# A change to a kernel

A Trainium2 kernel in raw Bass. Each change is traced through the code before it is run; then its result is given, and at the end why.

## The inputs

From the reference program:

~~~python
kernel_name = 'mk_prb_d2_jaxref_r8_f5b2c4'
~~~

The reference program's inputs, by name, type and shape:

~~~text
L0_attn_x: float32 [16, 256, 128]
L0_attn_Wq: float32 [128, 128]
L0_attn_Wk: float32 [128, 128]
L0_attn_Wv: float32 [128, 128]
L0_attn_Wo: float32 [128, 128]
L0_ffn_Wg: float32 [128, 8]
L0_ffn_bg: float32 [8]
L0_ffn_W1: float32 [8, 128, 512]
L0_ffn_b1: float32 [8, 512]
L0_ffn_W2: float32 [8, 512, 128]
L0_ffn_b2: float32 [8, 128]
L1_attn_w_qkv: float32 [128, 384]
L1_attn_w_proj: float32 [128, 128]
L1_attn_b_proj: float32 [128]
L1_ffn_W_r: float32 [128, 128]
L1_ffn_W_k: float32 [128, 128]
L1_ffn_W_v: float32 [128, 128]
L1_ffn_mu_r: float32 [128]
L1_ffn_mu_k: float32 [128]
~~~

## The kernel

This version passes the check below. Parts that the changes do not touch are left out, as marked.

~~~python
from contextlib import ExitStack
import numpy as np
import concourse.bass as bass
from concourse import mybir
P = 128
D = 128
H, DH = 16, 8
B, T = 16, 256
TOK = B * T
NT = TOK // P
GT = 4
NG = NT // GT
NE, HID, TOPK = 8, 512, 2
NC = HID // P
NS = TOK * TOPK // P + NE - 1
EPS_LN, EPS_DEN, EPS_GATE = 1e-5, 1e-6, 1e-8
BIG = 3.0e38
# ... lines 18 to 24 stand in the diff
    _at += _n
NCONST = _at
def constant_table():
    c = np.zeros((P, NCONST), np.float32)
    row, col = np.arange(P)[:, None], np.arange(P)[None, :]
    def put(name, a):
        lo, hi = CONSTS[name]
        c[:, lo:hi] = a
    put("ident", row == col)
# ... lines 34 to 40 stand in the diff
    ang = (np.arange(T, dtype=np.float32)[:, None] * inv[None, :].astype(np.float32)).astype(np.float32)
    cos, sin = np.cos(ang), np.sin(ang)
    cos = np.tile(np.concatenate([cos, cos], 1), (1, 2 * H))
    sin = np.tile(np.concatenate([sin, -sin], 1), (1, 2 * H))
    put("cos", cos.reshape(2, P, 2 * D).transpose(1, 0, 2).reshape(P, -1))
    put("sin", sin.reshape(2, P, 2 * D).transpose(1, 0, 2).reshape(P, -1))
    put("first", NE - np.arange(NE))
    put("tile_no", 1 + np.arange(NT))
    put("pair_no", 2 * row + np.arange(TOPK))
    put("slot_row", TOK * TOPK + 256 + row + P * np.arange(NS))
    return c
def build(nc, x_in, Wq, Wk, Wv, Wo, Wg, bg, W1, b1, W2, b2, w_qkv, w_proj, b_proj, W_r, W_k, W_v,
# ... lines 53 to 55 left out
    ds = bass.ds
    st = ExitStack()
    def sbuf(name, shape, dt=f32):
        return st.enter_context(nc.sbuf_tensor(name, shape, dt))
    def sem(name):
        return st.enter_context(nc.semaphore(name))
# ... lines 62 to 64 left out
    def const(name):
        lo, hi = CONSTS[name]
        return cst[:, lo:hi]
    ident = const("ident")
    x_sb = sbuf("x_sb", [P, NT, D])
    xn = [sbuf(f"xn{p}", [P, GT, D]) for p in range(2)]
# ... lines 71 to 76 left out
    wT = sbuf("wT", [P, 7, P])
    wg_sb = sbuf("wg_sb", [P, NE])
    wqkv2 = sbuf("wqkv2", [P, 3 * D])
    wproj = sbuf("wproj", [P, D])
    mu = sbuf("mu", [P, 2])
# ... lines 82 to 86 left out
    bias3 = sbuf("bias3", [3, NBIAS], bf16)
    ones_bf = sbuf("ones_bf", [P, P], bf16)
# ... lines 89 to 91 left out
    mv = [sbuf(f"mv{p}", [P, GT, 2]) for p in range(2)]
    ve = [sbuf(f"ve{p}", [P, GT]) for p in range(2)]
    rstd = [sbuf(f"rstd{p}", [P, GT]) for p in range(2)]
    mhalf = sbuf("mhalf", [P, GT])
    eps_ln = sbuf("eps_ln", [P, GT])
# ... lines 97 to 127 left out
    hid = [sbuf(f"hid{n}", [P, HID]) for n in range(2)]
    hidT = [sbuf(f"hidT{n}", [P, NC, P]) for n in range(2)]
    outer = [sbuf(f"outer{r}", [P, H * DH * DH])[:, :] for r in range(2)]
    cq = sbuf("cq", [P, H * DH * DH])[:, :]
    att = sbuf("att", [P, 5, D])
# ... lines 133 to 141 stand in the diff
    bias_in, bias_split, bias_rows = sem("bias_in"), sem("bias_split"), sem("bias_rows")
    small_ready, pool_const = sem("small_ready"), sem("pool_const")
    ln_stats, ln_mv, ve_ready, rstd_ready = sem("ln_stats"), sem("ln_mv"), sem("ve_ready"), sem("rstd_ready")
    xn_ready, xT_ps, xT_ready = sem("xn_ready"), sem("xT_ps"), sem("xT_ready")
    xn_saved = [sem("xn_saved0"), sem("xn_saved1")]
    lg_ps, lg_ready, qkv_ps, qkv_raw = sem("lg_ps"), sem("lg_ready"), sem("qkv_ps"), sem("qkv_raw")
    route, gate_in, gate_exp = sem("route"), sem("gate_in"), sem("gate_exp")
    rank_in, rank_ps = sem("rank_in"), sem("rank_ps")
    hot_half = sem("hot_half")
    hot_ready, tab_ps, exp_ready, idx_ready = sem("hot_ready"), sem("tab_ps"), sem("exp_ready"), sem("idx_ready")
    sine_ready, cosine_ready, rot_ready, phi_parts, phi_ready = (
        sem("sine_ready"), sem("cosine_ready"), sem("rot_ready"), sem("phi_parts"), sem("phi_ready"))
    xg_in = [sem(f"xg_in{n}") for n in range(NX)]
    xgT_ps, xgT_ready, up_ps, gelu_ready = sem("xgT_ps"), sem("xgT_ready"), sem("up_ps"), sem("gelu_ready")
    hT_ps, hT_ready, down_ps, ye_ready = sem("hT_ps"), sem("hT_ready"), sem("down_ps"), sem("ye_ready")
    ye_out = [sem(f"ye_out{n}") for n in range(NX)]
    outer_ready, cum_ps, cq_ready, num_ready, y_ready = (
        sem("outer_ready"), sem("cum_ps"), sem("cq_ready"), sem("num_ready"), sem("y_ready"))
    den_ready, rden_ready, yT_ps, yT_ready, o_ps, o_ready, x_attn = (
        sem("den_ready"), sem("rden_ready"), sem("yT_ps"), sem("yT_ready"), sem("o_ps"), sem("o_ready"), sem("x_attn"))
    ITS = NG // 2
    def after_first(it):
        return not (isinstance(it, int) and it == 0)
# ... lines 165 to 167 left out
    def stats1_vector(v, g, p):
        for k in range(GT):
            last = nc.vector.bn_stats(stats[p][:, k, :], x_sb[:, ds(g * GT + k, 1), :])
        last.then_inc(ln_stats, 1)
        wait_alone(v, ln_stats, g + 1)
        for k in range(GT):
            last = nc.vector.bn_aggr(mv[p][:, k, :], stats[p][:, k, :])
        last.then_inc(ln_mv, 1)
    def norm1_vector(v, g, p):
        v.wait_ge(rstd_ready, g + 1)
        if not (isinstance(g, int) and g < 2):
            v.wait_ge(xT_ps, g - 1)
            v.wait_ge(xn_saved[p], (g // 2) * 16)
        for k in range(GT):
            last = nc.vector.tensor_scalar(xn[p][:, k, :], x_sb[:, ds(g * GT + k, 1), :].rearrange("p a d -> p (a d)"),
                                           mv[p][:, k, 0:1], rstd[p][:, k:k + 1], ALU.subtract, ALU.mult)
        last.then_inc(xn_ready, 1)
    def rstd_pool(pool, g, p):
        pool.wait_ge(ln_mv, g + 1)
        nc.gpsimd.tensor_tensor(ve[p][:, :], mv[p][:, :, 1], eps_ln[:, :], ALU.add).then_inc(ve_ready, 1)
        pool.wait_ge(ve_ready, g + 1)
        nc.gpsimd.tensor_tensor(rstd[p][:, :], ve[p][:, :], mhalf[:, :], ALU.pow).then_inc(rstd_ready, 1)
    def xT_tensor(pe, g, p):
        pe.wait_ge(xn_ready, g + 1)
        if not (isinstance(g, int) and g < 2):
            pe.wait_ge(xT_ready, g - 1)
        for k in range(GT):
            last = nc.tensor.transpose(ps[p][:, k * P:(k + 1) * P], xn[p][:, k, :], ident)
        last.then_inc(xT_ps, 1)
    def project1_tensor(pe, g, p):
        pe.wait_ge(xT_ready, g + 1)
        if not (isinstance(g, int) and g < 2):
# ... lines 200 to 210 left out
    def xT_scalar(act, g, p):
# ... lines 212 to 214 left out
        nc.scalar.copy(xT[p][:, :, :].rearrange("p a b -> p (a b)"), ps[p]).then_inc(xT_ready, 1)
# ... lines 216 to 223 left out
    def ahead_by_one(eng, first, then, between=None):
# ... lines 225 to 248 left out
    def xg_transpose(pe, base, s, shared=None):
# ... lines 250 to 256 left out
        nc.tensor.transpose(ps[6][:, 0:P], xg[n][:, :], ident).then_inc(xgT_ps, 1)
# ... lines 258 to 286 left out
    def out_copy(act, base, s):
# ... lines 288 to 291 left out
        nc.scalar.copy(ye[n][:, :], ps[7][:, 0:D]).then_inc(ye_ready, 1)
    def xgT_copy(act, base, s):
# ... lines 294 to 297 left out
        nc.scalar.copy(xgT[p][:, :], ps[6][:, 0:P]).then_inc(xgT_ready, 1)
# ... lines 299 to 304 left out
    def hidT_copy(act, base, s):
# ... lines 306 to 309 left out
        nc.scalar.copy(hidT[p][:, :, :].rearrange("p a b -> p (a b)"), ps[5]).then_inc(hT_ready, 1)
    def expert_scalar(act, base, s, last=NS, between=None):
# ... lines 312 to 323 left out
    def sine(pool, b, p):
# ... lines 325 to 328 left out
        nc.gpsimd.tensor_tensor(rot_e[p][:, :].rearrange("p (t c) -> p t c", t=2), tiles_of(b),
                                const("sin").rearrange("p (t c) -> p t c", t=2), ALU.mult).then_inc(sine_ready, 1)
    def rotary(v, b, p):
        if not (isinstance(b, int) and b < 2):
            v.wait_ge(phi_ready, b - 1)
        nc.vector.tensor_tensor(rot[p][:, :].rearrange("p (t c) -> p t c", t=2), tiles_of(b),
                                const("cos").rearrange("p (t c) -> p t c", t=2), ALU.mult).then_inc(cosine_ready, 1)
# ... lines 336 to 342 left out
    def exp_relu(act, b, p):
        act.wait_ge(rot_ready, b + 1)
        nc.scalar.activation(rot_e[p][:, :], rot[p][:, :], ACT.Exp)
        nc.scalar.activation(rot[p][:, :], rot[p][:, :], ACT.Relu).then_inc(phi_parts, 1)
    def phi(v, b, p):
        v.wait_ge(phi_parts, b + 1)
        nc.vector.scalar_tensor_tensor(out=tiles_of(b), in0=rot_e[p][:, :].rearrange("p (t c) -> p t c", t=2), scalar=1.0,
                                       in1=rot[p][:, :].rearrange("p (t c) -> p t c", t=2),
                                       op0=ALU.min, op1=ALU.add).then_inc(phi_ready, 1)
    def attn_outer(v, b, r):
# ... lines 353 to 359 left out
        nc.vector.tensor_tensor(outer[r].rearrange("p (h d e) -> p h d e", d=DH, e=DH),
                                k.unsqueeze(3).broadcast_to([P, H, DH, DH]),
                                vv.unsqueeze(2).broadcast_to([P, H, DH, DH]), ALU.mult).then_inc(outer_ready, 1)
    def attn_cumsum(pe, b, r):
        i = b * 2 + r
        pe.wait_ge(outer_ready, i + 1)
        if not (isinstance(i, int) and i == 0):
            pe.wait_ge(cq_ready, i * 2)
        for half in range(2):
            cols = slice(half * 512, half * 512 + 512)
            nc.tensor.matmul(ps[half], const("tri_incl"), outer[r][:, cols], start=True, stop=(r == 0))
            if r:
                nc.tensor.matmul(ps[half], const("ones"), outer[0][:, cols], start=False, stop=True)
        last = nc.tensor.matmul(ps[2][:, 0:D], const("tri_incl"), qkv3[:, ds(i, 1), D:2 * D],
                                start=True, stop=(r == 0))
        if r:
            last = nc.tensor.matmul(ps[2][:, 0:D], const("ones"), qkv3[:, ds(i - 1, 1), D:2 * D],
                                    start=False, stop=True)
        last.then_inc(cum_ps, 1)
    def attn_apply(v, b, r):
        i = b * 2 + r
        q = qkv3[:, ds(i, 1), 0:D].rearrange("p a c -> p (a c)")
        v.wait_ge(cum_ps, i + 1)
        nc.vector.tensor_tensor(cqk, ps[2][:, 0:D], q, ALU.mult).then_inc(cq_ready, 1)
        for half in range(2):
            last = nc.vector.tensor_tensor(
                cq[:, half * 512:half * 512 + 512].rearrange("p (c e) -> p c e", e=DH),
                ps[half].rearrange("p (c e) -> p c e", e=DH),
                qkv3[:, ds(i, 1), half * 64:half * 64 + 64].rearrange("p a c -> p (a c)").unsqueeze(2).broadcast_to([P, 64, DH]),
                ALU.mult)
        last.then_inc(cq_ready, 1)
    def attn_divide(v, i):
        v.wait_ge(cq_ready, i * 2 + 1)
        nc.vector.tensor_reduce(den, cqk.rearrange("p (h d) -> p h d", d=DH), AX.X, ALU.add).then_inc(den_ready, 1)
# ... lines 394 to 396 left out
        nc.vector.reciprocal(rden, den).then_inc(rden_ready, 1)
        v.wait_ge(cq_ready, i * 2 + 2)
        nc.vector.tensor_reduce(num.rearrange("p (h e) -> p h e", e=DH),
                                cq.rearrange("p (h d e) -> p h e d", d=DH, e=DH), AX.X, ALU.add).then_inc(num_ready, 1)
        v.wait_ge(num_ready, i + 1)
        v.wait_ge(rden_ready, i + 1)
        if not (isinstance(i, int) and i == 0):
            v.wait_ge(yT_ps, i)
        nc.vector.tensor_tensor(y_tok.rearrange("p (h e) -> p h e", e=DH), num.rearrange("p (h e) -> p h e", e=DH),
                                rden.unsqueeze(2).broadcast_to([P, H, DH]), ALU.mult).then_inc(y_ready, 1)
    def attn_transpose(pe, i, j):
        pe.wait_ge(y_ready, i + 1)
        pe.wait_ge(xgT_ready, j)
        nc.tensor.transpose(ps[6][:, P:2 * P], y_tok, ident).then_inc(yT_ps, 1)
    def attn_project(pe, i, j):
        pe.wait_ge(yT_ready, i + 1)
        pe.wait_ge(ye_ready, j)
        nc.tensor.matmul(ps[7][:, 0:D], yT0, wT[:, 3, :], start=True, stop=True).then_inc(o_ps, 1)
    def attn_yT(act, i):
        act.wait_ge(yT_ps, i + 1)
        if not (isinstance(i, int) and i == 0):
            act.wait_ge(o_ps, i)
        nc.scalar.copy(yT0, ps[6][:, P:2 * P]).then_inc(yT_ready, 1)
    def attn_o(act, i):
        act.wait_ge(o_ps, i + 1)
        if not (isinstance(i, int) and i == 0):
            act.wait_ge(x_attn, i)
        nc.scalar.copy(o_tok, ps[7][:, 0:D]).then_inc(o_ready, 1)
    def attn_add(pool, i):
        pool.wait_ge(o_ready, i + 1)
        nc.gpsimd.tensor_tensor(x_sb[:, i, :], o_tok, x_sb[:, i, :], ALU.add).then_inc(x_attn, 1)
    at = [0]
    def view(n):
# ... lines 430 to 449 stand in the diff
        sem("x1_ready"), sem("ln2_stats"), sem("ln2_mv"), sem("ve2_ready"), sem("rstd2_ready"))
    x1_part = sem("x1_part")
    xn2_ready, xT2_ps, xT2_ready, mu_x, mixed = sem("xn2_ready"), sem("xT2_ps"), sem("xT2_ready"), sem("mu_x"), sem("mixed")
# ... lines 453 to 475 stand in the diff
                last = nc.vector.scalar_tensor_tensor(
                    out=xi, in0=ymoe[p][:, (n * TOPK + k) * D:(n * TOPK + k + 1) * D],
                    scalar=sel[k][:, ds(g * GT + n, 1)], in1=xi, op0=ALU.mult, op1=ALU.add)
            last.then_inc(x1_part if k == 0 else x1_ready, 1)
            wait_alone(v, x1_part if k == 0 else x1_ready, g + 1)
        for n in range(GT):
            last = nc.vector.bn_stats(stats[p][:, n, :], x_sb[:, ds(g * GT + n, 1), :])
        last.then_inc(ln2_stats, 1)
        wait_alone(v, ln2_stats, g + 1)
# ... lines 485 to 651 stand in the diff
    with nc.Block() as block:
        @block.sync
        def _(sp):
            for lo, n, s in ((0, 2 * GT, x_first), (2 * GT, NT - 2 * GT, x_rest)):
                sp.dma_start(x_sb[:, lo:lo + n, :],
                             x_in.rearrange("b t d -> (b t) d").rearrange("(n p) d -> p n d", p=P)[:, lo:lo + n, :]
                             ).then_inc(s, 16)
            def save(it):
                for p in range(2):
                    g = it * 2 + p
                    sp.wait_ge(xn_ready, g + 1)
                    sp.dma_start(xn_dram.rearrange("(n p) d -> p n d", p=P)[:, ds(g * GT, GT), :], xn[p][:, :, :]
                                 ).then_inc(xn_saved[p], 16)
            save(0)
            sp.dma_start(w1_sb[:, :, :], W1.rearrange("e f h -> f e h")).then_inc(late_in, 16)
            sp.dma_start(w2_sb[:, :, :], W2.rearrange("e (c p) f -> p (e c) f", p=P)).then_inc(late_in, 16)
            with sp.Fori(1, ITS) as it:
# ... lines 669 to 687 stand in the diff
            act.dma_start(cst[:, :], consts).then_inc(consts_in, 16)
            for n, w in enumerate((Wq, Wk, Wv, Wo, W_r, W_k, W_v)):
                act.dma_start(w_raw[:, n, :], w).then_inc(wts_in, 16)
            act.dma_start(wg_sb[:, :], Wg).then_inc(wts_in, 16)
            act.dma_start(bias_sp[:, 0:NE * HID // P], b1.rearrange("e h -> (e h)").rearrange("(p c) -> p c", p=P)).then_inc(bias_in, 16)
            act.dma_start(bias_sp[:, NE * HID // P:BIASP // P], b2.rearrange("e h -> (e h)").rearrange("(p c) -> p c", p=P)).then_inc(bias_in, 16)
            act.dma_start(bias_sp[:, BIASP // P:NBIAS // P], b_proj.rearrange("(p c) -> p c", p=P)).then_inc(bias_in, 16)
            act.dma_start(bg_sb[:, :], bg.rearrange("(a e) -> a e", a=1).broadcast_to([P, NE])).then_inc(bias_in, 16)
            act.dma_start(mu[:, 0:1], mu_r.rearrange("(p c) -> p c", p=P)).then_inc(bias_in, 16)
            act.dma_start(mu[:, 1:2], mu_k.rearrange("(p c) -> p c", p=P)).then_inc(bias_in, 16)
            act.dma_start(wqkv2[:, :], w_qkv).then_inc(late_in, 16)
# ... lines 699 to 705 stand in the diff
                for lo, hi in ((0, BIAS2), (BIAS2, BIASP), (BIASP, NBIAS)):
                    act.dma_start(bias3[n:n + 1, lo:hi].rearrange("a (p c) -> a p c", p=P),
                                  bias_part[:, n, lo // P:hi // P]).then_inc(bias_rows, 16)
            act.wait_ge(gate_in, 1)
            nc.scalar.activation(rt[3][:, :, :], rt[3][:, :, :], ACT.Exp).then_inc(gate_exp, 1)
# ... lines 711 to 713 left out
            def step(b, base, s, p):
                i = b * 2 + s // 2
                after = s % 2 == 1 and not (isinstance(i, int) and i == 0)
# ... lines 717 to 719 left out
                if s == 2 and not (isinstance(b, int) and b > B - 2):
# ... lines 721 to 724 left out
            with act.Fori(1, NFULL // 2 - 1) as bb:
# ... lines 726 to 730 left out
                    step(b, b * SPI, s, b % 2)
            j = NFULL * SPI
            expert_scalar(act, 0, j, between=lambda: attn_yT(act, NT - 1))
            attn_o(act, NT - 1)
# ... lines 735 to 748 stand in the diff
            nc.gpsimd.memset(eps_ln[:, :], EPS_LN).then_inc(pool_const, 1)
            pool.wait_ge(pool_const, 2)
            def rs(it):
                for p in range(2):
                    rstd_pool(pool, it * 2 + p, p)
            rs(0)
            with pool.Fori(1, ITS) as it:
# ... lines 756 to 760 left out
            for p in range(2):
                pool.wait_ge(xn_saved[p], 16 * ITS)
            for j in range(AHEAD):
                gather(pool, j)
            for j in range(NS):
                if j + AHEAD < NS:
                    gather(pool, j + AHEAD)
                scatter(pool, j)
                if j % SPI == SPI - 2 and j // SPI < NFULL:
                    if j // SPI + 2 < B:
# ... lines 771 to 781 stand in the diff
            pe.wait_ge(wts_in, 16 * 8)
            for n in range(7):
                last = nc.tensor.transpose(ps[4 + n // 4][:, (n % 4) * P:(n % 4 + 1) * P], w_raw[:, n, :], ident)
            last.then_inc(wT_ps, 1)
            pe.wait_ge(wT_ready, 2)
# ... lines 787 to 789 left out
            pe.wait_ge(lg_ready, NG)
            nc.tensor.matmul(ps[0][:, 0:NT * NE], tri_bf[:, :], m_bf[:, :, :].rearrange(flat), start=True, stop=False)
            nc.tensor.matmul(ps[0][:, 0:NT * NE], ones_bf[:, :], cex_bf[:, :, :].rearrange(flat), start=False, stop=True)
            nc.tensor.matmul(ps[1][:, 0:NE], ones_bf[:, :], cin_bf[:, :], start=True, stop=True).then_inc(rank_ps, 1)
# ... lines 794 to 803 left out
            with pe.Fori(1, ITS) as it:
# ... lines 805 to 811 left out
            def expert(reg, j):
                pe.reg_load(reg, slot_exp[0:1, ds(j, 1)])
# ... lines 814 to 825 left out
            def step(b, base, s):
                i = b * 2 + s // 2
                if s % 2 == 0:
                    o = i - 1 if not (isinstance(i, int) and i < 2) else None
                    expert_tensor(base, s, yT=o, o=o, between=lambda: attn_cumsum(pe, b, s // 2))
                elif isinstance(i, int) and i == 0:
# ... lines 832 to 839 left out
            with pe.Fori(1, NFULL) as b:
                for s in range(SPI):
                    step(b, b * SPI, s)
            j = NFULL * SPI
            expert_tensor(0, j, yT=NT - 1, o=NT - 1, between=lambda: attn_transpose(pe, NT - 1, j + 4))
            attn_project(pe, NT - 1, j + 1)
            expert_tensor(0, j + 1, yT=NT, o=NT)
# ... lines 847 to 860 stand in the diff
            v.wait_ge(consts_in, 16)
            nc.vector.tensor_copy(ones_bf[:, :], const("ones"))
            nc.vector.tensor_copy(tri_bf[:, :], const("tri_excl"))
            nc.vector.tensor_copy(iota_bf[:, :], const("iota")).then_inc(small_ready, 1)
# ... lines 865 to 867 left out
            TS(one_mu[:, :], mu[:, :], -1.0, 1.0, ALU.mult, ALU.add)
# ... lines 869 to 882 left out
            def per_tile(a):
                return a.unsqueeze(2).broadcast_to([P, NT, NE])
            def per_expert(a):
                return a.unsqueeze(1).broadcast_to([P, NT, NE])
            def row(n):
# ... lines 888 to 890 left out
            v.wait_ge(lg_ready, NG)
            done(TT(logits, lg[:, :, :], per_expert(bg_sb[:, :]), ALU.add))
            cur = logits
            for k in range(TOPK):
                done(RED(row(k), cur, AX.X, ALU.max))
                done(TT(A3[0], cur, per_tile(row(k)), ALU.is_equal))
                done(TT(A3[0], A3[0], per_expert(const("first")), ALU.mult))
                done(RED(row(2), A3[0], AX.X, ALU.max))
                done(TT(oh[k][:, :, :], per_expert(const("first")), per_tile(row(2)), ALU.is_equal))
                if k == 0:
                    TT(A3[3], logits, per_tile(row(0)), ALU.subtract).then_inc(gate_in, 1)
                    done(nc.vector.scalar_tensor_tensor(out=A3[1], in0=oh[0][:, :, :], scalar=-BIG, in1=logits,
                                                        op0=ALU.mult, op1=ALU.add))
                    cur = A3[1]
            done(TT(A3[0], oh[0][:, :, :], oh[1][:, :, :], ALU.add))
            nc.vector.tensor_copy(m_bf[:, :, :], A3[0])
            a, b_, sh = 0, 1, 1
            while sh < NT:
                nc.vector.tensor_copy(rt[b_][:, 0:sh, :], rt[a][:, 0:sh, :])
                done(TT(rt[b_][:, sh:, :], rt[a][:, sh:, :], rt[a][:, 0:NT - sh, :], ALU.add))
# ... lines 911 to 914 left out
            done(TS(e8[:, 0, :], ps[1][:, 0:NE], float(P - 1), None, ALU.add))
# ... lines 916 to 919 left out
            for sh in (1, 2, 4):
                nc.vector.tensor_copy(e8[:, b2_, 0:sh], e8[:, a_, 0:sh])
                done(TT(e8[:, b2_, sh:], e8[:, a_, sh:], e8[:, a_, 0:NE - sh], ALU.add))
# ... lines 923 to 936 left out
            def onehots(it):
                for p in range(2):
# ... lines 939 to 949 left out
                    for k in range(TOPK):
                        TT(hot_val[p][:, 0, k, :, :], hot_hi[p][:, k, :, :],
                           const("tile_no")[:, ds(g * GT, GT)].unsqueeze(2).broadcast_to([P, GT, NS]), ALU.mult)
                        last = TS(hot_val[p][:, 1, k, :, :], hot_hi[p][:, k, :, :], const("pair_no")[:, k:k + 1], None, ALU.mult)
                    last.then_inc(hot_ready, 1)
            onehots(0)
            with v.Fori(1, ITS) as it:
                onehots(it)
            done(TT(cmp8[:, :, :], const("iota")[:, 0:NS].unsqueeze(2).broadcast_to([P, NS, NE]),
                    ends.unsqueeze(1).broadcast_to([P, NS, NE]), ALU.is_ge))
            done(RED(tab[:, 0, :], cmp8[:, :, :], AX.X, ALU.add))
            done(TS(tab[:, 0, :], tab[:, 0, :], float(NE - 1), None, ALU.min))
            nc.vector.tensor_copy(slot_exp[:, :], tab[:, 0, :]).then_inc(exp_ready, 1)
            v.wait_ge(tab_ps, NG)
            done(TS(tab[:, 1, :], ps[2][:, 0:NS], float(2 * P), -float(2 * P), ALU.mult, ALU.add))
            TS(tab[:, 3, :], ps[2][:, 0:NS], 0.0, None, ALU.is_equal)
            done(TT(tab[:, 2, :], ps[2][:, NS:2 * NS], tab[:, 1, :], ALU.add))
            done(TT(tab[:, 3, :], tab[:, 3, :], const("slot_row"), ALU.mult))
            done(TT(tab[:, 3, :], tab[:, 3, :], tab[:, 2, :], ALU.add))
# ... lines 969 to 973 left out
            RED(row(5), A3[3], AX.X, ALU.add)
            TT(A3[1], A3[3], oh[0][:, :, :], ALU.mult)
            done(TT(A3[2], A3[3], oh[1][:, :, :], ALU.mult))
            RED(row(6), A3[1], AX.X, ALU.add)
            RED(row(7), A3[2], AX.X, ALU.add)
            done(nc.vector.reciprocal(row(8), row(5)))
            TT(row(6), row(6), row(8), ALU.mult)
            done(TT(row(7), row(7), row(8), ALU.mult))
            done(nc.vector.scalar_tensor_tensor(out=row(9), in0=row(6), scalar=EPS_GATE, in1=row(7), op0=ALU.add, op1=ALU.add))
            done(nc.vector.reciprocal(row(10), row(9)))
            TT(sel[0][:, :], row(6), row(10), ALU.mult)
            done(TT(sel[1][:, :], row(7), row(10), ALU.mult))
# ... lines 986 to 1005 left out
            with v.Fori(1, B // 2 - 1) as bb:
                for p in range(2):
                    batch(bb * 2 + p, p, 2)
            batch(B - 2, 0, 1)
            batch(B - 1, 1, 0)
# ... lines 1011 to 1031 stand in the diff
        'L1_ffn_W_k', 'L1_ffn_W_v', 'L1_ffn_mu_r', 'L1_ffn_mu_k']
def kernel(**inputs):
    import concourse.bacc as _bacc
    from concourse.bass_utils import run_bass_kernel_spmd as _run
    nc = _bacc.Bacc("TRN2", target_bir_lowering=False, num_devices=1)
    arrays, args = {}, []
    for name in _INS:
        a = np.ascontiguousarray(inputs[name])
# ... lines 1040 to 1043 left out
    out = nc.dram_tensor("out_0", (B, T, D), mybir.dt.float32, kind="ExternalOutput").ap()
# ... lines 1045 to 1047 left out
~~~

## The check

Each version is built for the chip and then run in the instruction-level simulator with its race detector on. The run must end, and the outputs must be finite and agree with the reference within bounds. A version can fail by a data race, a semaphore race, a deadlock, NaN or inf, wrong values, a read of memory that it has not written, or a refusal by the build. The simulator fills memory that was never written with NaN and refuses most reads of bytes that still belong to an earlier tile.

## Change 1, to the kernel above

~~~diff
--- before.py
+++ after.py
@@ -18,7 +18,7 @@
 BIAS2, BIASP, NBIAS = NE * HID, NE * HID + NE * D, NE * HID + NE * D + D
 CONSTS = {}
 _at = 0
-for _name, _n in (("ident", P), ("tri_incl", P), ("tri_excl", P), ("ones", P), ("head_block", P),
+for _name, _n in (("ident", P), ("tri_incl", P), ("tri_excl", P), ("ones", P), ("head_mask", P + H),
                   ("iota", P), ("cos", 2 * 2 * P), ("sin", 2 * 2 * P), ("first", NE), ("tile_no", NT),
                   ("pair_no", TOPK), ("slot_row", NS)):
     CONSTS[_name] = (_at, _at + _n)
@@ -34,7 +34,7 @@
     put("tri_incl", row <= col)
     put("tri_excl", row < col)
     put("ones", 1.0)
-    put("head_block", row // DH == col // DH)
+    put("head_mask", np.concatenate([row // DH == col // DH, row // DH == np.arange(H)[None, :]], 1))
     put("iota", col + 0 * row)
     half = DH // 2
     inv = np.float32(10000.0) ** (-np.arange(half, dtype=np.float32) / np.float32(half))
@@ -133,9 +133,8 @@
     cqk, num, y_tok, yT0, o_tok = (att[:, n, :] for n in range(5))
     dens = sbuf("dens", [P, 2, H])
     den, rden = dens[:, 0, :], dens[:, 1, :]
-    ps = [st.enter_context(nc.psum_tensor(f"bank{n}", [P, 512], f32)) for n in range(8)]
-    for n in range(8):
-        ps[n] = ps[n][:, :]
+    ps_all = st.enter_context(nc.psum_tensor("banks", [P, 8 * 512], f32))
+    ps = [ps_all[:, n * 512:(n + 1) * 512] for n in range(8)]
     consts_in, wts_in, late_in = sem("consts_in"), sem("wts_in"), sem("late_in")
     x_first, x_rest = sem("x_first"), sem("x_rest")
     wT_ps, wT_ready = sem("wT_ps"), sem("wT_ready")
@@ -430,20 +429,23 @@
         at[0] += n
         return qkv[:, at[0] - n:at[0]]
     GP = GT * P
+    DA = D + H
     ymoe = [view(GT * TOPK * D) for _ in range(2)]
     xT2 = [view(2 * (T + 1)) for _ in range(2)]
     mix_t = [[view(GP) for _ in range(2)] for _ in range(2)]
     e_q, r_q, phi_q = view(GP), view(GP), view(GP)
     e_k, r_k, phi_k = view(GP), view(GP), view(GP)
-    v_aug = view(GT * (D + 1))
-    kvm = view(2 * D)
-    skm = view(2 * D)
-    rcp = view(GP)
+    v_aug = view(GT * DA).rearrange("p (n c) -> p n c", c=DA)
+    kvm = view(2 * DA).rearrange("p (b c) -> p b c", c=DA)
+    rcp = view(GT * H).rearrange("p (n h) -> p n h", h=H)
+    y1 = view(GP)
     yT1 = view(GP)
-    e_r, sig = view(GP), view(GP)
+    tanh_r = view(GP)
     k_act = view(GP)
     res = [outer[p][:, 0:GP] for p in range(2)]
     assert at[0] <= NT * 3 * D
+    kv_bank = ps_all[:, 2 * 512:4 * 512].rearrange("p (n c) -> p n c", c=2 * D)
+    nd_bank = ps_all[:, 6 * 512:8 * 512].rearrange("p (n c) -> p n c", c=256)
     g_exp = sem("g_exp")
     y_in = [sem("y_in0"), sem("y_in1")]
     x1_ready, ln2_stats, ln2_mv, ve2_ready, rstd2_ready = (
@@ -453,23 +455,26 @@
     q_ps, kv_ps, r_ps, kf_ps = sem("q_ps"), sem("kv_ps"), sem("r_ps"), sem("kf_ps")
     qparts, kparts, v_ready = sem("qparts"), sem("kparts"), sem("v_ready")
     phiq_ready, phik_ready, kact_ready = sem("phiq_ready"), sem("phik_ready"), sem("kact_ready")
-    KV_ps, KV_ready, nd_ps, rcp_ready, yT1_ready = sem("KV_ps"), sem("KV_ready"), sem("nd_ps"), sem("rcp_ready"), sem("yT1_ready")
-    er_ready, sig_parts, vf_ps, pr_ps = sem("er_ready"), sem("sig_parts"), sem("vf_ps"), sem("pr_ps")
-    out_parts, res_ready = sem("out_parts"), sem("res_ready")
+    KV_ps, KV_ready, nd_ps, rcp_ready, y1_ready = sem("KV_ps"), sem("KV_ready"), sem("nd_ps"), sem("rcp_ready"), sem("y1_ready")
+    yT1_ps, yT1_ready = sem("yT1_ps"), sem("yT1_ready")
+    tanh_ready, vf_ps, pr_ps = sem("tanh_ready"), sem("vf_ps"), sem("pr_ps")
+    ffn_ready, rest_ready, res_ready = sem("ffn_ready"), sem("rest_ready"), sem("res_ready")
     out_done = [sem("out_done0"), sem("out_done1")]
     pads = sem("pads")
-    def late(g):
-        return not isinstance(g, int)
-    def load_y(sp, it, p):
-        g = it * 2 + p
-        if late(it):
+    def from_(g, n):
+        return not isinstance(g, int) or g >= n
+    def till(g, n):
+        return not isinstance(g, int) or g <= n
+    def x1_of(g):
+        return x_sb[:, ds(g * GT, GT), :].rearrange("p a c -> p (a c)")
+    def load_y(sp, g, p):
+        if from_(g, 2):
             sp.wait_ge(x1_ready, g - 1)
         sp.dma_start(ymoe[p].rearrange("p (n c) -> p n c", n=GT),
                      y_dram[0:TOK * TOPK, :].rearrange("(n p k) d -> p n (k d)", p=P, k=TOPK)[:, ds(g * GT, GT), :]
                      ).then_inc(y_in[p], 16)
-    def front_vector(v, it, p):
-        g = it * 2 + p
-        v.wait_ge(y_in[p], (it + 1) * 16)
+    def combine(v, g, p):
+        v.wait_ge(y_in[p], (g // 2 + 1) * 16)
         for k in range(TOPK):
             for n in range(GT):
                 xi = x_sb[:, ds(g * GT + n, 1), :].rearrange("p a c -> p (a c)")
@@ -485,167 +490,229 @@
         for n in range(GT):
             last = nc.vector.bn_aggr(mv[p][:, n, :], stats[p][:, n, :])
         last.then_inc(ln2_mv, 1)
-    def norm2_vector(v, it, p):
-        g = it * 2 + p
+    def rstd2(pool, g, p):
+        pool.wait_ge(ln2_mv, g + 1)
+        nc.gpsimd.tensor_tensor(ve[p][:, :], mv[p][:, :, 1], eps_ln[:, :], ALU.add).then_inc(ve2_ready, 1)
+        pool.wait_ge(ve2_ready, g + 1)
+        nc.gpsimd.tensor_tensor(rstd[p][:, :], ve[p][:, :], mhalf[:, :], ALU.pow).then_inc(rstd2_ready, 1)
+    def norm2(v, g, p):
         v.wait_ge(rstd2_ready, g + 1)
-        if late(it):
+        if from_(g, 2):
             v.wait_ge(xT2_ps, g - 1)
         for n in range(GT):
             last = nc.vector.tensor_scalar(xn[p][:, n, :], x_sb[:, ds(g * GT + n, 1), :].rearrange("p a c -> p (a c)"),
                                            mv[p][:, n, 0:1], rstd[p][:, n:n + 1], ALU.subtract, ALU.mult)
         last.then_inc(xn2_ready, 1)
+    def xT2_transpose(pe, g, p):
+        pe.wait_ge(xn2_ready, g + 1)
+        if from_(g, 2):
+            pe.wait_ge(yT1_ready, g - 1)
+        elif g == 1:
+            pe.wait_ge(xT2_ready, 1)
+        for n in range(GT):
+            last = nc.tensor.transpose(ps[1][:, n * P:(n + 1) * P], xn[p][:, n, :], ident)
+        last.then_inc(xT2_ps, 1)
     def xT2_of(p):
         return xT2[p].rearrange("p (b t) -> p b t", t=T + 1)
-    def mix_vector(v, it, p):
-        g = it * 2 + p
+    def xT2_copy(act, g, p):
+        act.wait_ge(xT2_ps, g + 1)
+        if from_(g, 2):
+            act.wait_ge(q_ps, g - 1)
+            act.wait_ge(mixed, g - 1)
+        nc.scalar.copy(xT2_of(p)[:, :, 1:T + 1], ps[1].rearrange("p (b t) -> p b t", t=T)).then_inc(xT2_ready, 1)
+        act.wait_ge(xT2_ready, g + 1)
+        if from_(g, 2):
+            act.wait_ge(kf_ps, g - 1)
+        for m in range(2):
+            last = nc.scalar.activation(mix_t[p][m].rearrange("p (b t) -> p b t", t=T), xT2_of(p)[:, :, 1:T + 1],
+                                        ACT.Copy, scale=mu[:, m:m + 1])
+        last.then_inc(mu_x, 1)
+    def mix(v, g, p):
         v.wait_ge(mu_x, g + 1)
         for m in range(2):
             t = mix_t[p][m].rearrange("p (b t) -> p b t", t=T)
             last = nc.vector.scalar_tensor_tensor(out=t, in0=xT2_of(p)[:, :, 0:T], scalar=one_mu[:, m:m + 1],
                                                   in1=t, op0=ALU.mult, op1=ALU.add)
         last.then_inc(mixed, 1)
-    def back_vector(v, it, p):
-        g = it * 2 + p
+    def phi_k_vector(v, g):
         v.wait_ge(kparts, g + 1)
+        if from_(g, 1):
+            v.wait_ge(KV_ps, g)
         nc.vector.scalar_tensor_tensor(out=phi_k, in0=e_k, scalar=1.0, in1=r_k, op0=ALU.min, op1=ALU.add
                                        ).then_inc(phik_ready, 1)
+    def phi_q_vector(v, g):
         v.wait_ge(qparts, g + 1)
+        if from_(g, 1):
+            v.wait_ge(nd_ps, g)
         nc.vector.scalar_tensor_tensor(out=phi_q, in0=e_q, scalar=1.0, in1=r_q, op0=ALU.min, op1=ALU.add
                                        ).then_inc(phiq_ready, 1)
+    def square_keys(v, g):
         v.wait_ge(kf_ps, g + 1)
-        nc.vector.tensor_scalar(k_act, ps[5], 0.0, None, ALU.max).then_inc(kact_ready, 1)
-        v.wait_ge(kact_ready, g * 2 + 1)
-        nc.vector.tensor_tensor(k_act, k_act, k_act, ALU.mult).then_inc(kact_ready, 1)
-        v.wait_ge(er_ready, g + 1)
-        nc.vector.tensor_scalar(sig, e_r, 1.0, None, ALU.add).then_inc(sig_parts, 1)
+        if from_(g, 1):
+            v.wait_ge(vf_ps, g)
+        nc.vector.scalar_tensor_tensor(out=k_act, in0=ps[5], scalar=0.0, in1=ps[5], op0=ALU.max, op1=ALU.mult
+                                       ).then_inc(kact_ready, 1)
+    def mask_KV(v, g):
         v.wait_ge(KV_ps, g + 1)
-        for b in range(2):
-            nc.vector.tensor_tensor(kvm[:, b * D:(b + 1) * D], ps[0][:, b * 256:b * 256 + D], const("head_block"), ALU.mult)
-            last = nc.vector.tensor_scalar(skm[:, b * D:(b + 1) * D], const("head_block"), ps[0][:, b * 256 + D:b * 256 + D + 1],
-                                           None, ALU.mult)
-        last.then_inc(KV_ready, 1)
-        v.wait_ge(sig_parts, g * 2 + 1)
-        nc.vector.reciprocal(sig, sig).then_inc(sig_parts, 1)
+        if from_(g, 1):
+            v.wait_ge(nd_ps, g)
+        nc.vector.tensor_tensor(kvm, ps[0].rearrange("p (b c) -> p b c", b=2)[:, :, 0:DA],
+                                const("head_mask").unsqueeze(1).broadcast_to([P, 2, DA]), ALU.mult
+                                ).then_inc(KV_ready, 1)
+    def divide(v, g):
         v.wait_ge(nd_ps, g + 1)
-        nc.vector.reciprocal(rcp, ps[6]).then_inc(rcp_ready, 1)
+        nc.vector.reciprocal(rcp, nd_bank[:, :, D:DA]).then_inc(rcp_ready, 1)
         v.wait_ge(rcp_ready, g + 1)
-        nc.vector.tensor_tensor(yT1, ps[1], rcp, ALU.mult).then_inc(yT1_ready, 1)
+        if from_(g, 1):
+            v.wait_ge(yT1_ps, g)
+        nc.vector.tensor_tensor(y1.rearrange("p (n h d) -> p n h d", h=H, d=DH),
+                                nd_bank[:, :, 0:D].rearrange("p n (h d) -> p n h d", d=DH),
+                                rcp.unsqueeze(3).broadcast_to([P, GT, H, DH]), ALU.mult).then_inc(y1_ready, 1)
+    def ffn(v, g, p):
         v.wait_ge(vf_ps, g + 1)
-        v.wait_ge(sig_parts, g * 2 + 2)
-        if late(it):
-            v.wait_ge(out_done[p], it * 16)
-        nc.vector.tensor_tensor(res[p], ps[2], sig, ALU.mult).then_inc(out_parts, 1)
-        v.wait_ge(out_parts, g * 2 + 1)
-        nc.vector.tensor_tensor(res[p], res[p], x_sb[:, ds(g * GT, GT), :].rearrange("p a c -> p (a c)"),
-                                ALU.add).then_inc(out_parts, 1)
-        v.wait_ge(out_parts, g * 2 + 2)
+        v.wait_ge(tanh_ready, g + 1)
+        if from_(g, 2):
+            v.wait_ge(out_done[p], g // 2 * 16)
+        nc.vector.scalar_tensor_tensor(out=res[p], in0=tanh_r, scalar=1.0, in1=ps[5], op0=ALU.add, op1=ALU.mult
+                                       ).then_inc(ffn_ready, 1)
+    def add_x1(pool, g, p):
+        pool.wait_ge(ffn_ready, g + 1)
+        nc.gpsimd.tensor_tensor(res[p], res[p], x1_of(g), ALU.add).then_inc(rest_ready, 1)
+    def finish(v, g, p):
+        v.wait_ge(rest_ready, g + 1)
         v.wait_ge(pr_ps, g + 1)
-        nc.vector.tensor_tensor(res[p], ps[3], res[p], ALU.add).then_inc(res_ready, 1)
-    def front_scalar(act, it, p):
-        g = it * 2 + p
-        act.wait_ge(xT2_ps, g + 1)
-        if late(it):
-            act.wait_ge(kv_ps, g - 1)
-            act.wait_ge(mixed, g - 1)
-        nc.scalar.copy(xT2_of(p)[:, :, 1:T + 1], ps[7].rearrange("p (b t) -> p b t", t=T)).then_inc(xT2_ready, 1)
-        act.wait_ge(xT2_ready, g + 1)
-        if late(it):
-            act.wait_ge(kf_ps, g - 1)
-        for m in range(2):
-            last = nc.scalar.activation(mix_t[p][m].rearrange("p (b t) -> p b t", t=T), xT2_of(p)[:, :, 1:T + 1],
-                                        ACT.Copy, scale=mu[:, m:m + 1])
-        last.then_inc(mu_x, 1)
-    def back_scalar(act, it, p):
-        g = it * 2 + p
-        notfirst = late(it) or p
+        nc.vector.tensor_tensor(res[p], ps[6], res[p], ALU.add).then_inc(res_ready, 1)
+    def k_scalar(act, g):
         act.wait_ge(kv_ps, g + 1)
-        if notfirst:
+        if from_(g, 1):
             act.wait_ge(phik_ready, g)
             act.wait_ge(KV_ps, g)
-        for hf in range(2):
-            kk = ps[2 + hf].rearrange("p (n c) -> p n c", c=2 * D)
-            nc.scalar.activation(e_k[:, hf * 256:hf * 256 + 256].rearrange("p (n c) -> p n c", c=D), kk[:, :, 0:D], ACT.Exp)
-            last = nc.scalar.activation(r_k[:, hf * 256:hf * 256 + 256].rearrange("p (n c) -> p n c", c=D), kk[:, :, 0:D], ACT.Relu)
-        last.then_inc(kparts, 1)
-        for hf in range(2):
-            kk = ps[2 + hf].rearrange("p (n c) -> p n c", c=2 * D)
-            last = nc.scalar.copy(v_aug.rearrange("p (n c) -> p n c", c=D + 1)[:, hf * 2:hf * 2 + 2, 0:D], kk[:, :, D:2 * D])
-        last.then_inc(v_ready, 1)
+        nc.scalar.activation(e_k.rearrange("p (n c) -> p n c", c=D), kv_bank[:, :, 0:D], ACT.Exp)
+        nc.scalar.activation(r_k.rearrange("p (n c) -> p n c", c=D), kv_bank[:, :, 0:D], ACT.Relu).then_inc(kparts, 1)
+        nc.scalar.copy(v_aug[:, :, 0:D], kv_bank[:, :, D:2 * D]).then_inc(v_ready, 1)
+    def q_scalar(act, g):
         act.wait_ge(q_ps, g + 1)
-        if notfirst:
+        if from_(g, 1):
             act.wait_ge(phiq_ready, g)
-        nc.scalar.activation(e_q, ps[1], ACT.Exp)
-        nc.scalar.activation(r_q, ps[1], ACT.Relu).then_inc(qparts, 1)
+        nc.scalar.activation(e_q, ps[7], ACT.Exp)
+        nc.scalar.activation(r_q, ps[7], ACT.Relu).then_inc(qparts, 1)
+    def yT1_copy(act, g):
+        act.wait_ge(yT1_ps, g + 1)
+        if from_(g, 1):
+            act.wait_ge(pr_ps, g)
+        nc.scalar.copy(yT1, ps[1]).then_inc(yT1_ready, 1)
+    def gate_scalar(act, g):
         act.wait_ge(r_ps, g + 1)
-        if notfirst:
-            act.wait_ge(sig_parts, g * 2 - 1)
-        nc.scalar.activation(e_r, ps[4], ACT.Exp, scale=-1.0).then_inc(er_ready, 1)
-    def front_tensor(pe, it, p):
-        g = it * 2 + p
-        pe.wait_ge(xn2_ready, g + 1)
-        if late(it) or p:
-            pe.wait_ge(xT2_ready, g)
+        if from_(g, 1):
+            act.wait_ge(ffn_ready, g)
+        nc.scalar.activation(tanh_r, ps[4], ACT.Tanh, scale=0.5).then_inc(tanh_ready, 1)
+    def qkv_tensor(pe, g, p):
+        pe.wait_ge(xT2_ready, g + 1)
+        if from_(g, 1):
+            pe.wait_ge(v_ready, g)
         for n in range(GT):
-            last = nc.tensor.transpose(ps[7][:, n * P:(n + 1) * P], xn[p][:, n, :], ident)
-        last.then_inc(xT2_ps, 1)
-    def back_tensor(pe, it, p):
-        g = it * 2 + p
-        notfirst = late(it) or p
-        pe.wait_ge(xT2_ready, g + 1)
-        if notfirst:
-            pe.wait_ge(res_ready, g)
-        for n in range(GT):
-            last = nc.tensor.matmul(ps[2 + n // 2][:, (n % 2) * 256:(n % 2) * 256 + 256],
-                                    xT2_of(p)[:, n // 2, 1 + (n % 2) * P:1 + (n % 2) * P + P],
+            last = nc.tensor.matmul(kv_bank[:, n, :], xT2_of(p)[:, n // 2, 1 + (n % 2) * P:1 + (n % 2) * P + P],
                                     wqkv2[:, D:3 * D], start=True, stop=True)
         last.then_inc(kv_ps, 1)
-        if notfirst:
-            pe.wait_ge(yT1_ready, g)
-        nc.tensor.matmul(ps[1], wqkv2[:, 0:D], xT2_of(p)[:, :, 1:T + 1], start=True, stop=True).then_inc(q_ps, 1)
+        if from_(g, 1):
+            pe.wait_ge(y1_ready, g)
+        nc.tensor.matmul(ps[7], wqkv2[:, 0:D], xT2_of(p)[:, :, 1:T + 1], start=True, stop=True).then_inc(q_ps, 1)
+    def y1_transpose(pe, g):
+        pe.wait_ge(y1_ready, g + 1)
+        for n in range(GT):
+            last = nc.tensor.transpose(ps[1][:, n * P:(n + 1) * P], y1[:, n * P:(n + 1) * P], ident)
+        last.then_inc(yT1_ps, 1)
+    def rk_tensor(pe, g, p):
         pe.wait_ge(mixed, g + 1)
-        if notfirst:
-            pe.wait_ge(er_ready, g)
+        if from_(g, 1):
+            pe.wait_ge(tanh_ready, g)
         for n in range(GT):
             last = nc.tensor.matmul(ps[4][:, n * P:(n + 1) * P], mix_t[p][0][:, n * P:(n + 1) * P], wT[:, 4, :],
                                     start=True, stop=True)
         last.then_inc(r_ps, 1)
-        if notfirst:
-            pe.wait_ge(kact_ready, g * 2 - 1)
+        if from_(g, 1):
+            pe.wait_ge(ffn_ready, g)
         nc.tensor.matmul(ps[5], wT[:, 5, :], mix_t[p][1], start=True, stop=True).then_inc(kf_ps, 1)
+    def project2_tensor(pe, g):
+        pe.wait_ge(yT1_ready, g + 1)
+        for n in range(GT):
+            o = ps[6][:, n * P:(n + 1) * P]
+            nc.tensor.matmul(o, yT1[:, n * P:(n + 1) * P], wproj[:, :], start=True, stop=False)
+            last = nc.tensor.matmul(o, ones_bf[0:3, :], bias3[:, BIASP:BIASP + D], start=False, stop=True)
+        last.then_inc(pr_ps, 1)
+    def KV_tensor(pe, g):
         pe.wait_ge(phik_ready, g + 1)
         pe.wait_ge(v_ready, g + 1)
-        if notfirst:
+        if from_(g, 1):
             pe.wait_ge(KV_ready, g)
         for b in range(2):
             for r in range(2):
                 n = 2 * b + r
-                last = nc.tensor.matmul(ps[0][:, b * 256:b * 256 + D + 1], phi_k[:, n * D:(n + 1) * D],
-                                        v_aug[:, n * (D + 1):(n + 1) * (D + 1)], start=(r == 0), stop=(r == 1))
+                last = nc.tensor.matmul(ps[0][:, b * 256:b * 256 + DA], phi_k[:, n * D:(n + 1) * D],
+                                        v_aug[:, n, :], start=(r == 0), stop=(r == 1))
         last.then_inc(KV_ps, 1)
-        pe.wait_ge(kact_ready, g * 2 + 2)
+    def values_tensor(pe, g):
+        pe.wait_ge(kact_ready, g + 1)
         for n in range(GT):
-            last = nc.tensor.matmul(ps[2][:, n * P:(n + 1) * P], k_act[:, n * P:(n + 1) * P], wT[:, 6, :],
+            last = nc.tensor.matmul(ps[5][:, n * P:(n + 1) * P], k_act[:, n * P:(n + 1) * P], wT[:, 6, :],
                                     start=True, stop=True)
         last.then_inc(vf_ps, 1)
+    def nd_tensor(pe, g):
         pe.wait_ge(KV_ready, g + 1)
         pe.wait_ge(phiq_ready, g + 1)
-        for b in range(2):
-            cols = slice(b * T, b * T + T)
-            nc.tensor.matmul(ps[1][:, cols], kvm[:, b * D:(b + 1) * D], phi_q[:, cols], start=True, stop=True)
-            last = nc.tensor.matmul(ps[6][:, cols], skm[:, b * D:(b + 1) * D], phi_q[:, cols], start=True, stop=True)
+        if from_(g, 1):
+            pe.wait_ge(res_ready, g)
+        for n in range(GT):
+            last = nc.tensor.matmul(nd_bank[:, n, 0:DA], phi_q[:, n * P:(n + 1) * P], kvm[:, n // 2, :],
+                                    start=True, stop=True)
         last.then_inc(nd_ps, 1)
-        pe.wait_ge(yT1_ready, g + 1)
-        for n in range(GT):
-            o = ps[3][:, n * P:(n + 1) * P]
-            nc.tensor.matmul(o, yT1[:, n * P:(n + 1) * P], wproj[:, :], start=True, stop=False)
-            last = nc.tensor.matmul(o, ones_bf[0:3, :], bias3[:, BIASP:BIASP + D], start=False, stop=True)
-        last.then_inc(pr_ps, 1)
-    def rstd2(pool, it, p):
-        g = it * 2 + p
-        pool.wait_ge(ln2_mv, g + 1)
-        nc.gpsimd.tensor_tensor(ve[p][:, :], mv[p][:, :, 1], eps_ln[:, :], ALU.add).then_inc(ve2_ready, 1)
-        pool.wait_ge(ve2_ready, g + 1)
-        nc.gpsimd.tensor_tensor(rstd[p][:, :], ve[p][:, :], mhalf[:, :], ALU.pow).then_inc(rstd2_ready, 1)
+    def group_tensor(pe, g, p):
+        qkv_tensor(pe, g, p)
+        if from_(g, 1):
+            y1_transpose(pe, g - 1)
+        rk_tensor(pe, g, p)
+        if till(g, NG - 2):
+            xT2_transpose(pe, g + 1, 1 - p)
+        if from_(g, 1):
+            project2_tensor(pe, g - 1)
+        KV_tensor(pe, g)
+        values_tensor(pe, g)
+        nd_tensor(pe, g)
+    def group_vector(v, g, p):
+        if till(g, NG - 2):
+            norm2(v, g + 1, 1 - p)
+        if till(g, NG - 3):
+            combine(v, g + 2, p)
+        phi_k_vector(v, g)
+        square_keys(v, g)
+        phi_q_vector(v, g)
+        if from_(g, 1):
+            finish(v, g - 1, 1 - p)
+        mask_KV(v, g)
+        if till(g, NG - 2):
+            mix(v, g + 1, 1 - p)
+        ffn(v, g, p)
+        divide(v, g)
+    def group_scalar(act, g, p):
+        k_scalar(act, g)
+        if from_(g, 1):
+            yT1_copy(act, g - 1)
+        q_scalar(act, g)
+        gate_scalar(act, g)
+        if till(g, NG - 2):
+            xT2_copy(act, g + 1, 1 - p)
+    def group_pool(pool, g, p):
+        if till(g, NG - 3):
+            rstd2(pool, g + 2, p)
+        add_x1(pool, g, p)
+    def groups(eng, group):
+        for g in range(2):
+            group(eng, g, g)
+        with eng.Fori(1, ITS - 1) as it:
+            for p in range(2):
+                group(eng, it * 2 + p, p)
+        for g in range(NG - 2, NG):
+            group(eng, g, g % 2)
     NFULL = NT // 2
     SPI = 4
     TAIL = NS - NFULL * SPI
@@ -669,19 +736,18 @@
                 save(it)
             for n in range(NX):
                 sp.wait_ge(ye_out[n], 16 * len(range(n, NS, NX)))
-            load_y(sp, 0, 0)
-            load_y(sp, 0, 1)
-            def save_out(it, p):
-                g = it * 2 + p
+            for g in range(2):
+                load_y(sp, g, g)
+            def save_out(g, p):
                 sp.wait_ge(res_ready, g + 1)
                 sp.dma_start(out.rearrange("b t d -> (b t) d").rearrange("(n p) d -> p n d", p=P)[:, ds(g * GT, GT), :],
                              res[p].rearrange("p (n d) -> p n d", n=GT)).then_inc(out_done[p], 16)
             with sp.Fori(1, ITS) as it:
                 for p in range(2):
-                    load_y(sp, it, p)
-                    save_out(it - 1, p)
+                    load_y(sp, it * 2 + p, p)
+                    save_out((it - 1) * 2 + p, p)
             for p in range(2):
-                save_out(ITS - 1, p)
+                save_out(NG - 2 + p, p)
                 sp.wait_ge(out_done[p], 16 * ITS)
         @block.scalar
         def _(act):
@@ -699,7 +765,8 @@
             act.dma_start(wproj[:, :], w_proj).then_inc(late_in, 16)
             act.wait_ge(wT_ps, 1)
             nc.scalar.copy(wT[:, 0:4, :].rearrange("p a b -> p (a b)"), ps[4]).then_inc(wT_ready, 1)
-            nc.scalar.copy(wT[:, 4:7, :].rearrange("p a b -> p (a b)"), ps[5][:, 0:3 * P]).then_inc(wT_ready, 1)
+            nc.scalar.copy(wT[:, 4:6, :].rearrange("p a b -> p (a b)"), ps[5][:, 0:2 * P])
+            nc.scalar.activation(wT[:, 6, :], ps[5][:, 2 * P:3 * P], ACT.Copy, scale=0.5).then_inc(wT_ready, 1)
             ahead_by_one(act, xT_scalar, project1_scalar)
             act.wait_ge(bias_split, 5)
             for n in range(3):
@@ -735,14 +802,8 @@
             for j in range(j + 1, NS):
                 expert_scalar(act, 0, j)
             act.wait_ge(pads, 3)
-            front_scalar(act, 0, 0)
-            front_scalar(act, 0, 1)
-            back_scalar(act, 0, 0)
-            back_scalar(act, 0, 1)
-            with act.Fori(1, ITS) as it:
-                for p in range(2):
-                    front_scalar(act, it, p)
-                    back_scalar(act, it, p)
+            xT2_copy(act, 0, 0)
+            groups(act, group_scalar)
         @block.gpsimd
         def _(pool):
             nc.gpsimd.memset(mhalf[:, :], -0.5).then_inc(pool_const, 1)
@@ -771,11 +832,9 @@
                         sine(pool, j // SPI + 2, j // SPI % 2)
                 if j % 2 and j // 2 - 1 in range(NT):
                     attn_add(pool, j // 2 - 1)
-            for p in range(2):
-                rstd2(pool, 0, p)
-            with pool.Fori(1, ITS) as it:
-                for p in range(2):
-                    rstd2(pool, it, p)
+            for g in range(2):
+                rstd2(pool, g, g)
+            groups(pool, group_pool)
         @block.tensor
         def _(pe):
             pe.wait_ge(consts_in, 16)
@@ -847,14 +906,10 @@
             for j in range(j + 2, NS):
                 expert_tensor(0, j)
             pe.wait_ge(pads, 3)
-            front_tensor(pe, 0, 0)
-            front_tensor(pe, 0, 1)
-            back_tensor(pe, 0, 0)
-            back_tensor(pe, 0, 1)
-            with pe.Fori(1, ITS) as it:
-                for p in range(2):
-                    front_tensor(pe, it, p)
-                    back_tensor(pe, it, p)
+            xT2_transpose(pe, 0, 0)
+            groups(pe, group_tensor)
+            y1_transpose(pe, NG - 1)
+            project2_tensor(pe, NG - 1)
         @block.vector
         def _(v):
             TT, TS, RED = nc.vector.tensor_tensor, nc.vector.tensor_scalar, nc.vector.tensor_reduce
@@ -1011,21 +1066,13 @@
             v.wait_ge(x_attn, NT)
             for p in range(2):
                 nc.vector.memset(xT2_of(p)[:, :, 0:1], 0.0).then_inc(pads, 1)
-            nc.vector.memset(v_aug.rearrange("p (n c) -> p n c", c=D + 1)[:, :, D:D + 1], 1.0).then_inc(pads, 1)
-            for p in range(2):
-                front_vector(v, 0, p)
-            for p in range(2):
-                norm2_vector(v, 0, p)
-            for p in range(2):
-                mix_vector(v, 0, p)
-            for p in range(2):
-                back_vector(v, 0, p)
-            with v.Fori(1, ITS) as it:
-                for p in range(2):
-                    front_vector(v, it, p)
-                    norm2_vector(v, it, p)
-                    mix_vector(v, it, p)
-                    back_vector(v, it, p)
+            nc.vector.memset(v_aug[:, :, D:DA], 1.0).then_inc(pads, 1)
+            combine(v, 0, 0)
+            norm2(v, 0, 0)
+            combine(v, 1, 1)
+            mix(v, 0, 0)
+            groups(v, group_vector)
+            finish(v, NG - 1, 1)
     return st
 _INS = ['L0_attn_x', 'L0_attn_Wq', 'L0_attn_Wk', 'L0_attn_Wv', 'L0_attn_Wo', 'L0_ffn_Wg', 'L0_ffn_bg', 'L0_ffn_W1',
         'L0_ffn_b1', 'L0_ffn_W2', 'L0_ffn_b2', 'L1_attn_w_qkv', 'L1_attn_w_proj', 'L1_attn_b_proj', 'L1_ffn_W_r',
~~~

### Trace

1. The diff in order:
 - `head_block` [P,128] becomes `head_mask` [P,144].
 - The eight PSUM tensors become one, `ps_all` [P,4096], with `ps[n]` as slices.
 - The layer-2 views are redrawn: `v_aug`, `kvm`, `rcp`, `y1`, `tanh_r`, `kv_bank` (banks 2-3) and `nd_bank` (banks 6-7).
 - New semaphores: `y1_ready`, `yT1_ps`, `tanh_ready`, `ffn_ready`, `rest_ready`.
 - `load_y` and `combine` take g.
 - The layer-2 stages are split up and re-ordered by `group_tensor`, `group_vector`, `group_scalar` and `group_pool`, driven by `groups`.
 - SP: `load_y` and `save_out` take g.
 - `wT[:, 6]` is scaled by 0.5.
 - Prologues and epilogues are rewritten.

2. Constants. `row // DH == col // DH` is 128 wide and `row // DH == np.arange(H)` is 16 wide, 144 together, equal to P + H. The table grows 64 bytes per partition, which is small.

3. Does the view arena still fit? In fp32 elements:
 - ymoe 2048, xT2 1028 (3076), mix_t 2048 (5124), six GP views 3072 (8196)
 - v_aug 4·144 = 576 (8772), kvm 288 (9060), rcp 64 (9124)
 - y1, yT1, tanh_r and k_act 2048 (11172)
 
 The assert allows 32·3·128 = 12288, so the arena fits.

4. PSUM regions. Each `kv_bank[:, n, :]` output is 256 columns, half a bank. Each `nd_bank[:, n, 0:DA]` output is 144 columns at offset 256n, so n=0,1 lie in bank 6 and n=2,3 in bank 7, with no crossing. Each `ps[0]` KV output is 144 columns at 0 or 256. Both batches finish their accumulation (r=0, then r=1) in turn, so the second `start=True` interrupts no open group.

5. Bank 1 holds `xT2_transpose(g+1)` and `y1_transpose(g-1)`. Before the latter, `qkv_tensor` has run `pe.wait_ge(xT2_ready, g + 1)`, so the ScalarE read is over. Before the former, `pe.wait_ge(yT1_ready, g - 1)` with argument g+1 asks for g, which is `yT1_copy(g-1)`. For g+1=1 the `elif` waits for `xT2_ready` 1. These lines order bank 1.

6. Banks 6 and 7. The q matmul into `ps[7]` waits for `y1_ready` g, after divide(g-1) has read. `nd_tensor(g)` waits for `phiq_ready` g+1 (q has been read) and `res_ready` g (finish(g-1) has read `ps[6]`). `project2_tensor(g-1)` writes `ps[6]` after `yT1_ready` g, which follows y1_ready g. These are ordered. For bank 5, values waits for `kact_ready` g+1 and the next kf waits for `ffn_ready` g.

7. `square_keys` passes `in0=ps[5]` and `in1=ps[5]`, two tensor inputs in PSUM. The Trainium skill's PSUM page says a VectorE instruction may take at most one tensor input from PSUM, and that the second is read as zeros with no error. By that rule `k_act` becomes 0 and the FFN term vanishes: a values fault, if this instruction's result ever reaches the output. Whether the builder also refuses it is not stated there.

8. The gate arithmetic: sigmoid(r) = 0.5·(1 + tanh(r/2)). `scale=0.5` in Tanh, `scalar=1.0` added in `ffn`, and 0.5 folded into `wT[:, 6, :]` together reproduce it.

9. Can all queues advance? NG = 32/4 = 8 and ITS = 4. SP issues, in order:
 - `load_y(0)`, `load_y(1)`
 - it=1: `load_y(2)`, `save_out(0)`, `load_y(3)`, `save_out(1)`
 - it=2: `load_y(4)`, `save_out(2)`, and so on.
 
 `load_y(2)` waits for `x1_ready` 1, given by combine(0). `save_out(0)` then runs `sp.wait_ge(res_ready, g + 1)`, that is `res_ready` ≥ 1.

10. VectorE, first trips. The prologue runs combine(0), norm2(0), combine(1), mix(0). combine(0) and combine(1) need `y_in[0]` and `y_in[1]` at 16, from the first two loads. group_vector(0) runs norm2(1), then combine(2), which needs `y_in[0]` ≥ (2//2+1)·16 = 32 from `load_y(2)`: available. Then phi_k, square_keys and phi_q run; `from_(0, 1)` is false, so there is no finish; then mask_KV, mix(1), ffn(0) and divide(0).

11. The other queues in group 0. PE runs qkv(0), rk(0) and xT2_transpose(1) after norm2(1), then KV(0), values(0) and nd(0). ScalarE runs k, q, gate and xT2_copy(1). Pool runs rstd2(2) after combine(2), then add_x1(0) after ffn(0). Group 0 therefore completes, with `rest_ready` = 1 and `res_ready` still 0.

12. group_vector(1, p=1) runs norm2(2), then, since `till(1, NG - 3)` tests 1 ≤ 5, `combine(v, g + 2, p)` = combine(3, p=1). Its first line is `v.wait_ge(y_in[p], (g // 2 + 1) * 16)`: `y_in[1]` ≥ (3//2+1)·16 = 32. Only `load_y(1)` has added 16 to `y_in[1]`; the other 16 comes from `load_y(3)`.

13. `load_y(3)` stands after `save_out(0)` on SP, and that is waiting for `res_ready` ≥ 1. Who increments `res_ready`? Only `finish`. `finish(0)` is called by group_vector(1) through `finish(v, g - 1, 1 - p)`, after combine(3), phi_k(1), square_keys(1) and phi_q(1). VectorE cannot reach it past the wait for `y_in[1]`. The cycle:
 - VectorE combine(3) waits on SP `load_y(3)`.
 - SP, at `save_out(0)`, waits on `finish(0)`.
 - `finish(0)` lies behind combine(3).

14. Could anything else release it? `y_in` is incremented only in `load_y`, and the new SP text has no other load between. Before the change, the old `back_vector` finished groups 0 and 1 before the front stage of group 2, so the same SP order had its results in time. Prefetching two groups ahead and delaying finish by one removed that. DMA speed does not matter, because `load_y(3)` is never issued.

15. The remaining waits, briefly. xT2_copy(g+1) asks for `q_ps` g, `mixed` g and `kf_ps` g, all from group g-1. ffn(g) asks for `out_done[p]` at 16·(g//2), from save_out(g-2). Neither lies on the cycle, which closes first.

16. Ranking. The wait cycle between SP and VectorE is certain on every schedule and is met at group 1. The double PSUM input executes in group 0, but by the skill's account raises no error, and a wrong result could be compared only after a run that ends. A build refusal of that operand is the remaining alternative. The forecast is a run that stops with SP at `save_out(0)` and VectorE at combine(3).

Verdict before the run: it deadlocks (chance of passing: 3 in 100).

### Result

The version was refused by the build.

~~~text
AssertionError: scalar_tensor_tensor: in0 and in1 cannot both be in PSUM; an instruction reads at most one non-scalar input from PSUM (copy one to SBUF first)
  line 1074, in _: groups(v, group_vector)
  line 710, in groups: group(eng, g, g)
  line 687, in group_vector: square_keys(v, g)
  line 553, in square_keys: nc.vector.scalar_tensor_tensor(out=k_act, in0=ps[5], scalar=0.0, in1=ps[5], op0=ALU.max, op1=ALU.mult
~~~

## Trying a fix

Step 7 found it: line 553 in `square_keys` has `ps[5]` as `in0` and `in1`, which the assertion refuses. One read must come from SBUF. Behind it stand the cycle of steps 12 to 14 and `project2_tensor(pe, NG - 1)`, whose `yT1_ready` 8 ScalarE never gives.

~~~diff
--- before.py
+++ after.py
@@ -551,6 +551,7 @@
         if from_(g, 1):
             v.wait_ge(vf_ps, g)
-        nc.vector.scalar_tensor_tensor(out=k_act, in0=ps[5], scalar=0.0, in1=ps[5], op0=ALU.max, op1=ALU.mult
-                                       ).then_inc(kact_ready, 1)
+        nc.vector.tensor_scalar(k_act, ps[5], 0.0, None, ALU.max).then_inc(kact_ready, 1)
+        v.wait_ge(kact_ready, g * 2 + 1)
+        nc.vector.tensor_tensor(k_act, k_act, k_act, ALU.mult).then_inc(kact_ready, 1)
     def mask_KV(v, g):
         v.wait_ge(KV_ps, g + 1)
@@ -653,5 +654,5 @@
         last.then_inc(KV_ps, 1)
     def values_tensor(pe, g):
-        pe.wait_ge(kact_ready, g + 1)
+        pe.wait_ge(kact_ready, g * 2 + 2)
         for n in range(GT):
             last = nc.tensor.matmul(ps[5][:, n * P:(n + 1) * P], k_act[:, n * P:(n + 1) * P], wT[:, 6, :],
@@ -737,14 +738,16 @@
             for n in range(NX):
                 sp.wait_ge(ye_out[n], 16 * len(range(n, NS, NX)))
-            for g in range(2):
-                load_y(sp, g, g)
+            for g in range(4):
+                load_y(sp, g, g % 2)
             def save_out(g, p):
                 sp.wait_ge(res_ready, g + 1)
                 sp.dma_start(out.rearrange("b t d -> (b t) d").rearrange("(n p) d -> p n d", p=P)[:, ds(g * GT, GT), :],
                              res[p].rearrange("p (n d) -> p n d", n=GT)).then_inc(out_done[p], 16)
-            with sp.Fori(1, ITS) as it:
+            save_out(0, 0)
+            with sp.Fori(2, ITS) as it:
                 for p in range(2):
                     load_y(sp, it * 2 + p, p)
-                    save_out((it - 1) * 2 + p, p)
+                    save_out(it * 2 + p - 3, 1 - p)
+            save_out(NG - 3, 1)
             for p in range(2):
                 save_out(NG - 2 + p, p)
@@ -805,4 +808,5 @@
             xT2_copy(act, 0, 0)
             groups(act, group_scalar)
+            yT1_copy(act, NG - 1)
         @block.gpsimd
         def _(pool):
~~~

`k_act` is clamped, waited for and squared in SBUF; counts 2g+1 and 2g+2 match both waits. SP issues load g+3 before save g, and each load waits for a combine that VectorE reaches earlier. The last `yT1_copy` supplies `yT1_ready` 8. Risks are a build refusal in the stages after `square_keys`, not built so far, a race in the new group order, or wrong values. The recounted waits show none, so a pass is likelier. Chance of passing: 82 in 100.

The patched version passed the check.

The run confirms the three mends together: the build accepts the program, it ends, and its values agree. Neither hang was tested alone, nor was the patched version run on a chip. The patch cures the fault but gives up the fusion of max and square. The forecast's "each load waits for a combine" is false for groups 0 and 1: `from_(g, 2)` gives them no such wait.

## Why change 1 failed

The deciding rule is that a VectorE instruction takes at most one tensor input from PSUM; one bank named twice still makes two inputs. The message states it, as does the Trainium skill's PSUM page. Before the change, the max went from `ps[5]` into SBUF and `k_act` was squared there, so each instruction kept to the rule.

The printed code bears out two further faults, though no run showed them: a queue must not wait for work that lies behind its own unissued load, and a wait for a count needs a producer for every group, the last included.

On a chip. The build refuses this version, so no program exists and nothing reaches a chip.

The trace in hindsight. Step 7 found the operand pair and quoted the rule, but left the build's answer open. Step 16 then ranked a wait cycle first. Its statement that the double PSUM input executes in group 0 is false, as is its forecast of a run that stops, because no program was built. This check on the operands' memory acts while the instruction is being built, so it precedes any hang. The rule in step 7 already made the operand pair illegal, and that pointed to a refusal by the build.

The cycle of steps 12 to 14 holds by the printed code, though it was not run. The patched version removes it: four loads are issued first, so `load_y` of group 3 stands before `save_out` of group 0.

Step 15 passed over the remaining waits briefly and missed another hang, also not run. `project2_tensor(pe, NG - 1)` waits for `yT1_ready` 8, but `yT1_copy(act, g - 1)` in `group_scalar` ends at group 6 and leaves 7. The patched version adds `yT1_copy(act, NG - 1)`.

To carry over. When a change fuses VectorE operations on a matmul result, count the tensor inputs that lie in PSUM, counting one bank named twice as two, and rank a breach of the one-input rule as a build refusal ahead of any hang. When a stage is delayed by one group, check that every engine's epilogue runs its last group.
